# A change to a kernel

A Trainium2 kernel in raw Bass. Each change is traced through the code before it is run; then its result is given, and at the end why.

## The inputs

From the reference program:

~~~python
kernel_name = 'mk_early_fusion_d1_tok_img1024_r4_e2f5bb'
~~~

The reference program's inputs, by name, type and shape:

~~~text
x: float32 [64, 3, 128, 128]
txt: float32 [64, 77, 256]
L0_tok_pixel_masks: float32 [4, 1, 168, 168]
L0_tok_conv_w: float32 [256, 3, 14, 14]
L0_tok_class_emb: float32 [256]
L0_tok_la_ln_q_g: float32 [256]
L0_tok_la_ln_q_b: float32 [256]
L0_tok_la_wq: float32 [256, 256]
L0_tok_la_ln_kv_g: float32 [256]
L0_tok_la_ln_kv_b: float32 [256]
L0_tok_la_wkv: float32 [256, 512]
L0_tok_la_proj_w: float32 [256, 256]
L0_tok_la_proj_b: float32 [256]
L0_tok_ga_ln_q_g: float32 [256]
L0_tok_ga_ln_q_b: float32 [256]
L0_tok_ga_wq: float32 [256, 256]
L0_tok_ga_ln_kv_g: float32 [256]
L0_tok_ga_ln_kv_b: float32 [256]
L0_tok_ga_wkv: float32 [256, 512]
L0_tok_ga_proj_w: float32 [256, 256]
L0_tok_ga_proj_b: float32 [256]
L0_tok_mod_w: float32 [256, 256]
L0_tok_mod_b: float32 [256]
L0_attn_w_qkv: float32 [768, 256]
L0_attn_w_proj: float32 [256, 256]
L0_attn_b_proj: float32 [256]
L0_attn_q_gamma: float32 [16]
L0_attn_q_beta: float32 [16]
L0_attn_k_gamma: float32 [16]
L0_attn_k_beta: float32 [16]
L0_ffn_W_lin: float32 [256, 256]
L0_ffn_b_lin: float32 [256]
L0_ffn_gate_w: float32 [8, 256]
L0_ffn_left: float32 [8, 256, 4]
L0_ffn_right: float32 [8, 4, 256]
~~~

## The kernel

This version passes the check below. Parts that the changes do not touch are left out, as marked.

~~~python
import numpy as np
import concourse.bass as bass
import concourse.mybir as mybir
from contextlib import ExitStack
F32 = mybir.dt.float32
F32R = mybir.dt.float32r
BF16 = mybir.dt.bfloat16
ALU = mybir.AluOpType
ACT = mybir.ActivationFunctionType
AX_X = mybir.AxisListType.X
P = 128
C = 256
CC = C // P
IMAGES = 64
PATCH = 14
GRID = 3
WINDOWS = GRID * GRID
CELLS = GRID * GRID
TXT = 77
SEQ = WINDOWS + 1 + TXT
ALL_W = IMAGES * WINDOWS
PIXELS = 3 * PATCH * PATCH
KROWS = 120
KCH = -(-PIXELS // KROWS)
STEP_B = 13
STEP_W = STEP_B * WINDOWS
STEPS = -(-IMAGES // STEP_B)
WIN = [min(STEP_W, ALL_W - STEP_W * s) for s in range(STEPS)]
LH, LD = 8, 32
LOAD_CELLS = 3
HEADS, HD = 16, 16
GB = 4
GROUPS = IMAGES // GB
GT = GB * SEQ
TILES = 3
TP = GT // TILES
QUADS = HEADS // 4
ROW = 32
SP = SEQ + 1
EXPERTS, RANK = 8, 4
LR = EXPERTS * RANK
FFN_N = C + LR + EXPERTS
ROWS = ['la_proj_b', 'class_emb', 'ga_ln_q_g', 'ga_ln_q_b', 'ga_proj_b', 'mod_b', 'b_proj', 'b_lin']
TOKEN_ROWS = 6
COLS = ['la_ln_q_g', 'la_ln_kv_g', 'ga_ln_kv_g', 'la_ln_q_b', 'la_ln_kv_b', 'ga_ln_kv_b', 'mod_b', 'class_emb', 'ga_proj_b']
def counted(engine, semaphore, start=0):
    n = [start]
    def link(instruction):
        n[0] = n[0] + 1
        instruction.then_inc(semaphore, 1)
        engine.wait_ge(semaphore, n[0])
        return instruction
    return link
class Split:
    def __init__(self, hi, lo):
        self.hi, self.lo = hi, lo
    def chunks(self, pick, n=CC):
        return Split([pick(self.hi, c) for c in range(n)], [pick(self.lo, c) for c in range(n)])
class Constants:
    def __init__(self, nc, ctx):
        def sb(name, shape, dt=F32):
            return ctx.enter_context(nc.sbuf_tensor(name, shape, dt))
        self.ident = sb("ident", [P, P])
# ... lines 64 to 71 left out
        self.ones = sb("ones", [P, P])
# ... lines 73 to 79 left out
        self.patT = sb("patT", [P, CC, ALL_W])
# ... lines 81 to 83 left out
        self.S = {n: ctx.enter_context(nc.semaphore("k_" + n)) for n in names.split()}
        self.w_in = ctx.enter_context(nc.semaphore("k_w_in"))
        loads = "wc_in cols_in wl_in wq_in rows_in wg_in wt_in x_in0 x_in1 x_in2 st_rows0 st_rows1 st_txt"
        moves = "h_in0 h_in1 h_in2 h_in3 xT_in0 xT_in1 v_in0 v_in1 k_in00 k_in01 k_in10 k_in11"
        self.loads = {n: ctx.enter_context(nc.semaphore("l_" + n)) for n in (loads + " " + moves).split()}
        self.stored = [ctx.enter_context(nc.semaphore(f"stored{t}")) for t in range(TILES)]
    def place_raw(self, raw):
        self.raw = [raw[:, :, 0:2 * C], raw[:, :, 2 * C:3 * C]]
        self.uncentred = self.raw + [self.w_f[:]]
    def load_tables(self, nc, sp, io):
        sp.dma_start(self.b_proj[:], io['rows'][TOKEN_ROWS].unsqueeze(0).broadcast_to([P, C])
                     ).then_inc(self.S['rope_in'], 16)
        sp.dma_start(self.rope_in[:], io['rope']).then_inc(self.S['rope_in'], 16)
        sp.dma_start(self.rope_g[:], io['rope_g'].unsqueeze(0).broadcast_to([TP, 8, HD])).then_inc(self.S['rope_in'], 16)
    LOADS = 3 + 1 + TILES + 1
    def load_weights(self, nc, sp, io):
        sources = (io['w_qkv'][:, 0:2 * C], io['w_qkv'][:, 2 * C:3 * C], io['w_ffn'], io['w_proj'])
        for w, source in zip(self.uncentred + [self.w_p[:]], sources):
            sp.dma_start(w, source.rearrange("(k p) n -> p k n", p=P)).then_inc(self.w_in, 16)
        sp.wait_ge(self.S['zeroed'], 1)
        for t in range(TILES):
            sp.dma_start(self.right[LR * t:LR * (t + 1), t], io['right']).then_inc(self.w_in, 16)
        sp.dma_start(self.right[TILES * LR:TILES * LR + 1], io['rows'][TOKEN_ROWS + 1:TOKEN_ROWS + 2].unsqueeze(1).broadcast_to(
            [1, TILES, C])).then_inc(self.w_in, 16)
    def fill_early(self, nc, pool, link):
        link(nc.gpsimd.memset(self.ones[:], 1.0))
        link(nc.gpsimd.memset(self.mean_row[:], 1.0 / C))
        link(nc.gpsimd.memset(self.eps5[:], 1e-5))
        link(nc.gpsimd.memset(self.ident[:], 0.0))
        nc.gpsimd.affine_select(out=self.ident[:], in_=self.ident[:], compare_op=ALU.not_equal, fill=1.0, base=0,
                                pattern=[[-1, P]], channel_multiplier=1).then_inc(self.S['filled'], 1)
        nc.gpsimd.memset(self.right[:], 0.0).then_inc(self.S['zeroed'], 1)
    def fill_late(self, nc, pool, link):
        link(nc.gpsimd.memset(self.ident_b[:], 0.0))
        link(nc.gpsimd.affine_select(out=self.ident_b[:], in_=self.ident_b[:], compare_op=ALU.not_equal, fill=1.0,
                                     base=0, pattern=[[-1, P]], channel_multiplier=1))
        link(nc.gpsimd.memset(self.earlier[:], 1.0))
        link(nc.gpsimd.affine_select(out=self.earlier[:], in_=self.earlier[:], compare_op=ALU.is_gt, fill=0.0, base=0,
                                     pattern=[[1, EXPERTS], [-1, EXPERTS]], channel_multiplier=0))
# ... lines 123 to 129 left out
    def column_means(self, nc, pe, n, p_mm):
        w = self.uncentred[n]
        if n == 0:
            pe.wait_ge(self.w_in, 16 * self.LOADS)
        for c in range(CC):
            mm = nc.tensor.matmul(p_mm[:, 0:w.shape[2]], self.mean_row[:], w[:, c], start=(c == 0), stop=(c == CC - 1))
        mm.then_inc(self.S['w_mm'], 1)
# ... lines 137 to 149 left out
    def high(self, nc, act, n):
        w, raw = (self.w_qk, self.w_v)[n], self.raw[n]
        act.wait_ge(self.S['w_sub'], CC * (n + 1))
        if n == 0:
            act.wait_ge(self.S['w_ok'], CC)
        nc.scalar.copy(w.hi[:].bitcast(F32R), raw).then_inc(self.S['w_high'], 1)
    def low(self, nc, pool, n):
        w, raw = (self.w_qk, self.w_v)[n], self.raw[n]
        pool.wait_ge(self.S['w_high'], n + 1)
        nc.gpsimd.tensor_tensor(w.lo[:].bitcast(F32R), raw, w.hi[:], ALU.subtract).then_inc(self.S['w_low'], 1)
    def tables(self, nc, dve, link):
        dve.wait_ge(self.S['rope_in'], 48)
        shape = [TP, TILES, 2, HD]
        cos, sin = (self.rope_in[:, :, n].unsqueeze(2).broadcast_to(shape) for n in range(2))
        g = [self.rope_g[:, 2 * n:2 * n + 2].unsqueeze(1).broadcast_to(shape) for n in range(4)]
        nc.vector.tensor_tensor(self.tabs[:, 0], cos, g[0], ALU.mult)
        nc.vector.tensor_tensor(self.tabs[:, 1], sin, g[1], ALU.mult)
        nc.vector.tensor_tensor(self.rope_s[:], sin, g[3], ALU.mult)
        link(nc.vector.tensor_tensor(self.tabs[:, 2], cos, g[2], ALU.mult))
        nc.vector.tensor_tensor(self.tabs[:, 2], self.tabs[:, 2], self.rope_s[:], ALU.add).then_inc(self.S['tab_ok'], 1)
def table(text):
    return [(name, int(k), int(time)) for name, k, time in (step.split('.') for step in text.split())]
def play(windows, window_step, groups, group_step):
    turns = [(WINDOW_PERIOD * s + time, window_step, name, s, k) for s in range(STEPS) for name, k, time in windows]
    turns += [(GROUP_START + GROUP_PERIOD * g + time, group_step, name, g, k) for g in range(GROUPS) for name, k, time in groups]
    for _, step, name, n, k in sorted(turns, key=lambda turn: turn[0]):
        step(name, n, k)
def take(engine, freed, banks, semaphore, n):
    seen = []
    for bank in banks:
        if bank in freed and freed[bank] not in seen:
            seen.append(freed[bank])
            engine.wait_ge(*freed[bank])
        freed[bank] = (semaphore, n)
def wait(engine, semaphore, n):
    if n > 0:
        engine.wait_ge(semaphore, n)
WINDOW_ACT = table("""xhi.0.-129 xhi.1.-79 xhi.2.-48 pe.0.-34 xhi.3.-7 pe.1.3 xhi.4.7 xT.0.30 pe.2.34 xhi.5.78 xT.1.85 xT.2.89 pe.3.93
                pe.4.97 xhi.6.101 kv.0.109 xhi.7.115 xT.3.133 xhi.8.146 pe.5.153 kv.1.160 xT.4.167 kv.2.175
                kv.3.210 pe.6.216 xT.5.220 xT.6.249 pe.7.252 pe.8.270 kv.4.281 kv.5.313 xT.7.320 rstd.0.331
                xT.8.348 redT.0.352 red_rs.0.373 kv.6.418 kv.7.441 kv.8.447 exp.0.534 aggT.0.669 loT.0.712
                patT.0.741 lo_rs.0.745 g_exp.0.806 ga.0.881""")
WINDOW_DVE = table("""stats.0.-10 stats.1.48 xlo.0.55 stats.2.89 xlo.1.105 xlo.2.110 stats.3.147 xlo.3.162 xlo.4.172 stats.4.176
                stats.5.183 stats.6.224 xlo.5.231 xlo.6.257 stats.7.304 stats.8.310 red_var.0.331 xlo.7.338
                redb.0.342 xlo.8.375 q.0.380 q_kb.0.384 prod.0.400 score.0.427 prod.1.437 score.1.467 prod.2.477
                score.2.498 s_max.0.517 att.0.538 sum.0.593 sum.1.638 lo.0.695 lo_var.0.700 patch.0.730 gv.0.752
                g_m.0.774 g_att.0.818 gw.0.866 cls.0.960""")
WINDOW_PE = table("""conv.0.-55 conv.1.-26 conv.2.6 xT.0.24 xT.1.41 conv.3.45 xT.2.63 conv.4.72 kv.0.90 xT.3.120 xT.4.122 conv.5.125
                kv.1.143 kv.2.158 conv.6.172 xT.5.190 kv.3.193 conv.7.207 conv.8.225 xT.6.243 kv.4.246 kv.5.263
                xT.7.277 kv.6.289 xT.8.324 redT.0.345 q.0.368 kv.7.395 kv.8.430 aggT.0.663 proj.0.683 loT.0.707
                mod.0.718 patT.0.736 gv.0.738 gT.0.769 gB.0.850 ga.0.872 cl.0.910""")
WINDOW_POOL = table("""xlo.0.-120 xlo.1.-71 xlo.2.-39 xlo.3.2 xlo.4.16 red.1.31 red.2.40 xlo.5.86 red.3.101 red.4.110 xlo.6.118
                xlo.7.133 xlo.8.194 red.5.209 red.6.221 red.7.258 red.8.275 vw.0.551 vw.1.566 vw.2.582""")
WINDOW_SP = table("""x.0.-398 x.1.-64 x.2.-30 rows.0.736 cls.0.970""")
WINDOW_PERIOD = 403
PIECES = CELLS // LOAD_CELLS
X_SLOTS, XS_SLOTS, PE_SLOTS, XT_SLOTS, KV_SLOTS = 3, 3, 4, 3, 6
GV = C + LH
def patch_tokens(nc, io, consts, h_dram, sem):
    with ExitStack() as ctx:
        def sb(name, shape, dt=F32):
            return ctx.enter_context(nc.sbuf_tensor(name, shape, dt))
        def row(name):
            return rows[:, ROWS.index(name), :]
        def col(name):
            return cols[:, COLS.index(name)]
        ident, eps5 = consts.ident, consts.eps5
# ... lines 217 to 222 left out
        bias_q, bias_kv, bias_g = sb("bias_q", [P, C]), sb("bias_kv", [P, 2 * C]), sb("bias_g", [P, GV])
# ... lines 224 to 226 left out
        lnv, rstd = sb("lnv", [P, 2, CELLS]), sb("rstd", [P, 2, CELLS])
        red, redT = sb("red", [P, 2, C]), sb("redT", [P, CC, STEP_W])
        r_st, r_mv, r_ln, r_rs = sb("r_st", [P, 6]), sb("r_mv", [P, 2]), sb("r_ln", [P, 1]), sb("r_rs", [P, 1])
        q, q_k, q_kb = sb("q", [P, 2, C]), sb("q_k", [P, C]), sb("q_kb", [P, 2, LH])
        score, attn = sb("score", [P, 2, CELLS, LH]), sb("attn", [P, 2, CELLS, LH])
        smax, ssum = sb("smax", [P, LH]), sb("ssum", [P, LH])
        agg, agg_2, aggT = sb("agg", [P, C]), sb("agg_2", [P, C]), sb("aggT", [P, CC, STEP_W])
        redb, lo, loT = sb("redb", [P, C]), sb("lo", [P, C]), sb("loT", [P, CC, STEP_W])
        l_st, l_mv, l_ln, l_rs = sb("l_st", [P, 6]), sb("l_mv", [P, 2]), sb("l_ln", [P, 1]), sb("l_rs", [P, 1])
        patch = sb("patch", [P, 2, C])
        gv, gw = sb("gv", [P, GV]), sb("gw", [P, C])
        g_e, g_max, g_sum = sb("wg_e", [LH, STEP_B, WINDOWS]), sb("wg_max", [LH, STEP_B]), sb("wg_sum", [LH, STEP_B])
        gaT = sb("gaT", [P, CC, ROW])
        cls_out = sb("cls_out", [STEP_B, 2, C])
        kv = sb("kv", [P, KV_SLOTS, LOAD_CELLS, 2 * C])
# ... lines 242 to 255 left out
        p_conv = ctx.enter_context(nc.psum_tensor("p_conv", [P, 2, 2 * C], F32))
        p_xT = ctx.enter_context(nc.psum_tensor("p_xT", [P, 2, 4, P], F32))
        p_kv = ctx.enter_context(nc.psum_tensor("p_kv", [P, 2, 2 * C], F32))
        p_T = ctx.enter_context(nc.psum_tensor("p_T", [P, 4, P], F32))
        p_mm = ctx.enter_context(nc.psum_tensor("p_mm", [P, 2 * C], F32))
        names = ("w_hi w_lo wkv_ok wq_ok wg_ok "
                 "wide b_mm b_out cls_dve cls_act cls_pe fill "
                 "xs_hi xs_lo conv pe_out stat rstd xT xT_out xT_lo kv_mm kv_out red red_var red_rs redT redT_out q_mm q_ok q_kb "
                 "prod score s_max s_exp att vw agg aggT aggT_out proj redb lo lo_var lo_rs loT loT_out mod patch patT patT_out "
                 "gv_mm gv gT g_m g_exp g_att gB gw ga ga_out cl cls_ok").split()
        S = {**{n: sem(n) for n in names}, **consts.loads}
        x_in = [S[f"x_in{n}"] for n in range(X_SLOTS)]
        st_rows = [S[f"st_rows{n}"] for n in range(2)]
        st_txt = S['st_txt']
        PREPARED = 3
        CENTRE_PE, CENTRE_DVE = (3, 5, 6), (3, 4, 6)
        CLASS_PE, CLASS_DVE = ((1, 2), (1, 4), (1, 6)), ((0, 6), (1, 0), (1, 4), (1, 6))
        TXT_AT = [(2, 1), (2, 2), (3, 0), (3, 1)]
        def cell(s, n):
            m, piece, c = WIN[s], PIECES * s + n // LOAD_CELLS, n % LOAD_CELLS
            return m, CELLS * s + n, xcols[:, piece % X_SLOTS, :, c * m:(c + 1) * m]
        def ring(s, j):
            return (PIECES * s + j) % KV_SLOTS
        def heads(view):
            return view.rearrange("p n (h d) -> p n h d", h=LH)
        def sync(sp):
            h_rows = h_dram.rearrange("(b s) c -> b s c", s=SEQ)
            def weight(w, name, signal, c0=0, c1=None):
                sp.dma_start(w, io[name][:, c0:c1].rearrange("(k p) n -> p k n", p=w.shape[0])).then_inc(S[signal], 16)
            def step(name, s, k):
                M, half = WIN[s], s % 2
                if name == 'x':
                    q = PIECES * s + k
                    m = LOAD_CELLS * M
                    wait(sp, S['xs_lo'], LOAD_CELLS * (q - X_SLOTS + 1))
                    if s == 0 and k == 0:
                        weight(w_conv_raw, 'conv_w', 'wc_in')
# ... lines 293 to 325 left out
            def fill_pick():
                nc.gpsimd.memset(pick[:], 1.0).then_inc(S['fill'], 1)
                pool.wait_ge(S['fill'], 2)
                nc.gpsimd.affine_select(out=pick[:], in_=pick[:], compare_op=ALU.is_ge, fill=0.0, base=0,
                                        pattern=[[-WINDOWS, STEP_B]], channel_multiplier=1).then_inc(S['fill'], 1)
                pool.wait_ge(S['fill'], 3)
                nc.gpsimd.affine_select(out=pick[:], in_=pick[:], compare_op=ALU.is_ge, fill=0.0, base=WINDOWS - 1,
                                        pattern=[[WINDOWS, STEP_B]], channel_multiplier=-1).then_inc(S['fill'], 1)
# ... lines 334 to 371 left out
        def scalar(act, link):
            def widen(n):
                for c in range(CC):
                    nc.scalar.activation(beta_wide[:, n, c], consts.ones[:], ACT.Identity, scale=cols[:, 3 + n, c:c + 1])
                    last = nc.scalar.activation(gamma_wide[:, n, c], consts.mean_row[:], ACT.Identity, scale=cols[:, n, c:c + 1])
                last.then_inc(S['wide'], 1)
            def rstd_of(var, tmp, out, bias, scale=1.0):
                link(nc.scalar.activation(tmp, var, ACT.Ln, bias=bias, scale=scale))
                return nc.scalar.activation(out, tmp, ACT.Exp, scale=-0.5)
# ... lines 381 to 385 left out
            def step(name, s, k):
# ... lines 387 to 395 left out
                if name == 'pe':
                    act.wait_ge(S['conv'], n + 1)
                    if n >= PE_SLOTS:
                        old = n - PE_SLOTS
                        act.wait_ge(S['stat'], old + 1)
                        act.wait_ge(S['xT'], old + 1)
                        act.wait_ge(S['red'], (CELLS - 1) * (old // CELLS) + max(old % CELLS, 1))
                    nc.scalar.copy(pe[0:M, n % PE_SLOTS], p_conv[0:M, n % 2, 0:C]).then_inc(S['pe_out'], 1)
                    if s == 0 and k == 0:
# ... lines 405 to 413 left out
                    if s == 1 and k == 2:
                        act.wait_ge(S['cls_pe'], 1)
                        nc.scalar.copy(cls_T[:], p_T[:, 0:CC]).then_inc(S['cls_act'], 1)
                if name == 'xT':
                    act.wait_ge(S['xT'], n + 1)
                    wait(act, S['kv_mm'], n - XT_SLOTS + 1)
                    nc.scalar.copy(xT.hi[:, n % XT_SLOTS, :, 0:M].bitcast(F32R), p_xT[:, n % 2, 0:CC, 0:M]).then_inc(S['xT_out'], 1)
                if name == 'kv':
                    if n == 0:
                        act.wait_ge(S['w_lo'], 1)
                    act.wait_ge(S['kv_mm'], n + 1)
                    if k % LOAD_CELLS == 0:
                        wait(act, S['agg'], (n // LOAD_CELLS - KV_SLOTS) // PIECES + 1)
                    nc.scalar.copy(kv[0:M, ring(s, k // LOAD_CELLS), k % LOAD_CELLS], p_kv[0:M, n % 2]).then_inc(S['kv_out'], 1)
                if name == 'rstd':
                    act.wait_ge(S['stat'], CELLS * (s + 1))
                    wait(act, S['att'], s - 1)
                    rstd_of(mv[0:M, half, :, 1], lnv[0:M, half], rstd[0:M, half], eps5[0:M, 0:1]).then_inc(S['rstd'], 1)
                if name == 'red_rs':
# ... lines 433 to 435 left out
                if name == 'redT':
                    act.wait_ge(S['redT'], s + 1)
                    wait(act, S['q_mm'], s)
                    nc.scalar.copy(redT[:, :, 0:M], p_T[:, 0:CC, 0:M]).then_inc(S['redT_out'], 1)
                    if s == PREPARED - 1:
                        for part in range(2):
                            consts.high(nc, act, part)
                if name == 'exp':
                    act.wait_ge(S['s_max'], s + 1)
                    nc.scalar.activation(attn[0:M, half], attn[0:M, half], ACT.Exp).then_inc(S['s_exp'], 1)
                if name == 'aggT':
                    act.wait_ge(S['aggT'], s + 1)
                    wait(act, S['proj'], s)
                    nc.scalar.copy(aggT[:, :, 0:M], p_T[:, 0:CC, 0:M]).then_inc(S['aggT_out'], 1)
                if name == 'lo_rs':
                    act.wait_ge(S['lo_var'], s + 1)
                    wait(act, S['gv'], s)
                    rstd_of(l_mv[0:M, 1:2], l_ln[0:M], l_rs[0:M], eps5[0:M, 0:1]).then_inc(S['lo_rs'], 1)
                if name == 'loT':
                    act.wait_ge(S['loT'], s + 1)
                    wait(act, S['mod'], s)
                    wait(act, S['gv_mm'], s)
                    nc.scalar.copy(loT[:, :, 0:M], p_T[:, 0:CC, 0:M]).then_inc(S['loT_out'], 1)
# ... lines 459 to 469 left out
        def vector(dve, link):
            def moments(x, st, m_v, signal):
                link(nc.vector.bn_stats(st, x))
                nc.vector.bn_aggr(m_v, st).then_inc(S[signal], 1)
            def scale_and_centre(w, n, mean, signal):
                for c in range(CC):
                    nc.vector.scalar_tensor_tensor(w[:, c], w[:, c], cols[:, n, c:c + 1], mean, ALU.mult,
                                                   ALU.subtract).then_inc(S[signal], 1)
            def prepare_kv(part):
                if part == 0:
                    dve.wait_ge(S['b_mm'], 1)
                    scale_and_centre(w_kv_raw, 1, p_kv[:, 1], 'wkv_ok')
                    nc.vector.tensor_copy(bias_kv[:], p_kv[:, 0]).then_inc(S['b_out'], 1)
                if part == 1:
                    dve.wait_ge(S['w_hi'], 2)
                    nc.vector.tensor_tensor(w_kv.lo[:].bitcast(F32R), w_kv_raw[:], w_kv.hi[:], ALU.subtract).then_inc(S['w_lo'], 1)
            def prepare_q():
                dve.wait_ge(S['b_mm'], 2)
                nc.vector.tensor_scalar(bias_q[:], p_mm[:, 0:C], C ** -0.5, None, ALU.mult)
                scale_and_centre(w_q, 0, p_mm[:, C:2 * C], 'wq_ok')
# ... lines 490 to 514 left out
            def step(name, s, k):
# ... lines 516 to 546 left out
                if name == 'q_kb':
                    dve.wait_ge(S['q_ok'], s + 1)
                    wait(dve, S['q_kb'], s)
                    link(nc.vector.tensor_tensor(q_k[0:M], q[0:M, half], bias_kv[0:M, 0:C], ALU.mult))
                    nc.vector.reduce_sum(q_kb[0:M, half], q_k[0:M].rearrange("p (h d) -> p h d", h=LH), AX_X).then_inc(S['q_kb'], 1)
                if name == 'prod':
                    dve.wait_ge(S['q_ok'], s + 1)
                    dve.wait_ge(S['kv_out'], CELLS * s + LOAD_CELLS * (k + 1))
                    part = kv[0:M, ring(s, k), :, 0:C]
                    nc.vector.tensor_tensor(part, part, q[0:M, half].unsqueeze(1).broadcast_to([M, LOAD_CELLS, C]),
                                            ALU.mult).then_inc(S['prod'], 1)
                if name == 'score':
                    dve.wait_ge(S['prod'], PIECES * s + k + 1)
                    nc.vector.reduce_sum(score[0:M, half, LOAD_CELLS * k:LOAD_CELLS * (k + 1)], heads(kv[0:M, ring(s, k), :, 0:C]),
                                         AX_X).then_inc(S['score'], 1)
                if name == 's_max':
                    shape = [M, CELLS, LH]
                    dve.wait_ge(S['score'], PIECES * (s + 1))
                    dve.wait_ge(S['rstd'], s + 1)
                    dve.wait_ge(S['q_kb'], s + 1)
                    wait(dve, S['vw'], PIECES * (s - 1))
                    a = attn[0:M, half]
                    link(nc.vector.tensor_tensor(a, score[0:M, half], rstd[0:M, half].unsqueeze(2).broadcast_to(shape), ALU.mult))
                    link(nc.vector.tensor_tensor(a, a, q_kb[0:M, half].unsqueeze(1).broadcast_to(shape), ALU.add))
                    link(nc.vector.reduce_max(smax[0:M], a.rearrange("p n h -> p h n"), AX_X))
                    nc.vector.tensor_tensor(a, a, smax[0:M].unsqueeze(1).broadcast_to(shape), ALU.subtract).then_inc(S['s_max'], 1)
                    dve.wait_ge(S['s_max'], s + 1)
                if name == 'att':
                    shape = [M, CELLS, LH]
                    a = attn[0:M, half]
                    dve.wait_ge(S['s_exp'], s + 1)
                    link(nc.vector.reduce_sum(ssum[0:M], a.rearrange("p n h -> p h n"), AX_X))
                    link(nc.vector.reciprocal(ssum[0:M], ssum[0:M]))
                    link(nc.vector.tensor_tensor(a, a, ssum[0:M].unsqueeze(1).broadcast_to(shape), ALU.mult))
                    nc.vector.tensor_tensor(a, a, rstd[0:M, half].unsqueeze(2).broadcast_to(shape), ALU.mult).then_inc(S['att'], 1)
                if name == 'sum':
                    cells = kv[0:M, ring(s, 0):ring(s, 0) + PIECES, :, C:2 * C].rearrange("p j n c -> p c (j n)")
                    dve.wait_ge(S['vw'], PIECES * s + k + 2)
                    if k == 0:
                        wait(dve, S['aggT'], s)
                        link(nc.vector.reduce_sum(agg[0:M], cells[:, :, 0:2 * LOAD_CELLS], AX_X))
                        link(nc.vector.tensor_tensor(agg[0:M], agg[0:M], bias_kv[0:M, C:2 * C], ALU.add))
                    if k == 1:
                        link(nc.vector.reduce_sum(agg_2[0:M], cells[:, :, 2 * LOAD_CELLS:], AX_X))
                        nc.vector.tensor_tensor(agg[0:M], agg[0:M], agg_2[0:M], ALU.add).then_inc(S['agg'], 1)
                if name == 'redb':
                    if s == 0:
                        dve.wait_ge(S['wg_in'], 48)
                    dve.wait_ge(S['red'], (CELLS - 1) * (s + 1))
                    wait(dve, S['lo'], s)
                    nc.vector.scalar_tensor_tensor(redb[0:M], red[0:M, half], 1.0 / CELLS, row('la_proj_b')[0:M], ALU.mult,
                                                   ALU.add).then_inc(S['redb'], 1)
                if name == 'lo':
                    dve.wait_ge(S['proj'], s + 1)
                    dve.wait_ge(S['redb'], s + 1)
                    wait(dve, S['loT'], s)
                    wait(dve, S['lo_var'], s)
                    nc.vector.tensor_tensor(lo[0:M], p_mm[0:M, 0:C], redb[0:M], ALU.add).then_inc(S['lo'], 1)
                if name == 'lo_var':
                    dve.wait_ge(S['lo'], s + 1)
                    wait(dve, S['lo_rs'], s)
                    moments(lo[0:M], l_st[0:M], l_mv[0:M], 'lo_var')
                if name == 'patch':
                    dve.wait_ge(S['mod'], s + 1)
                    wait(dve, st_rows[half], 32 * (s // 2))
                    wait(dve, S['patT'], s - 1)
                    nc.vector.tensor_tensor(patch[0:M, half], p_mm[0:M, 0:C], row('mod_b')[0:M], ALU.add).then_inc(S['patch'], 1)
                if name == 'gv':
                    dve.wait_ge(S['gv_mm'], s + 1)
                    dve.wait_ge(S['lo_rs'], s + 1)
                    wait(dve, S['gT'], s)
                    wait(dve, S['gw'], s)
                    nc.vector.scalar_tensor_tensor(gv[0:M], p_mm[0:M, 0:GV], l_rs[0:M, 0:1], bias_g[0:M], ALU.mult,
                                                   ALU.add).then_inc(S['gv'], 1)
                if name == 'g_m':
                    dve.wait_ge(S['gT'], s + 1)
# ... lines 623 to 649 left out
        def tensor(pe_, freed):
            def use(bank, semaphore, n):
                take(pe_, freed, (bank,), semaphore, n)
            def mm(out, lhs, rhs):
                for c, (a, b) in enumerate(zip(lhs, rhs)):
                    mm_ = nc.tensor.matmul(out, a, b, start=(c == 0), stop=(c == len(lhs) - 1))
                return mm_
            def mm_split(out, lhs, rhs):
                parts = [(lhs.hi, rhs.hi), (lhs.hi, rhs.lo), (lhs.lo, rhs.hi)]
                return mm(out, [x.bitcast(F32R) for a, _ in parts for x in a], [x.bitcast(F32R) for _, b in parts for x in b])
            def transpose(out, x, M):
                for c in range(CC):
                    mm_ = nc.tensor.transpose(out[:, c, 0:M], x[:, c * P:(c + 1) * P], ident[0:M, 0:M])
                return mm_
            def chunks(w):
                return [w[:, c] for c in range(CC)]
            def bias_and_mean(n, bias, mean, w):
                pe_.wait_ge(S['wide'], (1, 0, 2).index(n) + 1)
                mm(bias, chunks(beta_wide[:, n]), chunks(w))
                mm(mean, chunks(gamma_wide[:, n]), chunks(w)).then_inc(S['b_mm'], 1)
            def prepare_kv():
                use('K0', S['b_out'], 1)
                use('K1', S['wkv_ok'], CC)
                pe_.wait_ge(S['wl_in'], 16)
                bias_and_mean(1, p_kv[:, 0], p_kv[:, 1], w_kv_raw)
            def prepare_q():
                use('M', S['wq_ok'], CC)
                pe_.wait_ge(S['wq_in'], 16)
                bias_and_mean(0, p_mm[:, 0:C], p_mm[:, C:2 * C], w_q)
# ... lines 679 to 697 left out
            def step(name, s, k):
# ... lines 699 to 726 left out
                if name == 'redT':
                    use('T', S['redT_out'], s + 1)
                    pe_.wait_ge(S['red'], (CELLS - 1) * (s + 1))
                    transpose(p_T, red[0:M, half], M).then_inc(S['redT'], 1)
                if name == 'q':
                    use('M', S['q_ok'], s + 1)
                    if s == 0:
                        pe_.wait_ge(S['wq_ok'], CC)
                    pe_.wait_ge(S['redT_out'], s + 1)
                    mm(p_mm[0:M, 0:C], [redT[:, c, 0:M] for c in range(CC)], chunks(w_q)).then_inc(S['q_mm'], 1)
                if name == 'aggT':
                    use('T', S['aggT_out'], s + 1)
                    pe_.wait_ge(S['agg'], s + 1)
                    transpose(p_T, agg[0:M], M).then_inc(S['aggT'], 1)
                if name == 'proj':
                    use('M', S['lo'], s + 1)
                    if s == 0:
                        pe_.wait_ge(S['wt_in'], 48)
                    pe_.wait_ge(S['aggT_out'], s + 1)
                    mm(p_mm[0:M, 0:C], [aggT[:, c, 0:M] for c in range(CC)], chunks(w_proj)).then_inc(S['proj'], 1)
                if name == 'loT':
                    use('T', S['loT_out'], s + 1)
                    pe_.wait_ge(S['lo'], s + 1)
                    transpose(p_T, lo[0:M], M).then_inc(S['loT'], 1)
                if name == 'mod':
                    use('M', S['patch'], s + 1)
                    pe_.wait_ge(S['loT_out'], s + 1)
                    mm(p_mm[0:M, 0:C], [loT[:, c, 0:M] for c in range(CC)], chunks(w_mod)).then_inc(S['mod'], 1)
                if name == 'gv':
                    use('M', S['gv'], s + 1)
                    if s == 0:
                        pe_.wait_ge(S['wg_ok'], CC)
                    pe_.wait_ge(S['loT_out'], s + 1)
                    mm(p_mm[0:M, 0:GV], [loT[:, c, 0:M] for c in range(CC)], chunks(w_g)).then_inc(S['gv_mm'], 1)
                if name == 'patT':
                    use('T', S['patT_out'], s + 1)
                    pe_.wait_ge(S['patch'], s + 1)
                    transpose(p_T, patch[0:M, half], M).then_inc(S['patT'], 1)
                if name == 'gT':
                    use('T', S['g_m'], s + 1)
                    pe_.wait_ge(S['gv'], s + 1)
                    nc.tensor.transpose(p_T[0:LH, 0, 0:M], gv[0:M, C:GV], ident[0:M, 0:M]).then_inc(S['gT'], 1)
                if name == 'gB':
                    use('T', S['gw'], s + 1)
# ... lines 771 to 790 left out
GROUP_ACT = table("""xhi.0.-161 rstd_a.0.-141 sq.0.-52 rstd_r.0.-1 sq.1.5 v.0.56 v.1.61 rstd_r.1.86 qkT.0.94
# ... lines 792 to 795 left out
GROUP_DVE = table("""stats.0.-397 stats.1.-348 stats.2.-342 eps.0.-316 rotate.0.-45 ss.0.-17 rotate.1.12 ss.1.53 rotate.2.146
# ... lines 797 to 799 left out
GROUP_PE = table("""qk.0.-70 qk.1.-13 v.0.39 qkT.0.81 qk.2.107 qkT.1.168 v.1.198 qkT.2.261 peak.0.265 mT.0.300 scores.0.309
# ... lines 801 to 804 left out
GROUP_POOL = table("""xc.0.-330 xlo.0.-130 add.0.-27 scale.0.6 shift.0.17 add.1.113 scale.1.126 shift.1.137 add.2.163
                scale.2.230 shift.2.241 hb.0.385 hb.1.650 hb.2.657 base.0.893 above.0.918 base.1.953 base.2.968""")
GROUP_SP = table("""cols.0.-564 rows.0.-500 values.0.96 place.0.191 place.1.275 values.1.323 store.0.1103 store.1.1107 store.2.1265""")
GROUP_PERIOD, GROUP_START = 288, 2100
H_SLOTS = 4
QR_KR_SET, MX_SET, VP_SET, TW_SET = 2, 3, 4, 5
LORA_TILES = [(0, 1), (2,)]
K_COLS = [(0, 2 * TP), (2 * TP, GT)]
V_TILES = [(0, 1), (2,)]
SEGMENTS = [[(b, t, max(SEQ * b, TP * t), min(SEQ * (b + 1), TP * (t + 1))) for b in range(GB) for t in tiles
             if max(SEQ * b, TP * t) < min(SEQ * (b + 1), TP * (t + 1))] for tiles in V_TILES]
V_PARTS = [sorted({n for n, part in enumerate(SEGMENTS) for segment in part if segment[0] == b}) for b in range(GB)]
def attention_ffn(nc, io, consts, h_dram, out_flat, sem, W):
    with ExitStack() as ctx:
        def sb(name, shape, dt=F32):
            return ctx.enter_context(nc.sbuf_tensor(name, shape, dt, side='right'))
        def ps(name, shape, dt=F32):
            return ctx.enter_context(nc.psum_tensor(name, shape, dt))
        ident, ident_b, tabs, earlier, pick_row = consts.ident, consts.ident_b, consts.tabs, consts.earlier, consts.pick_row
# ... lines 824 to 832 left out
        t1, t2 = sb("t1", [TP, 2, 2 * C]), sb("t2", [TP, 2, 2 * C])
        qkT = sb("qkT", [P, 2, 4, GT])
        qr = sb("qr", [P, 2, QUADS, GT + 2])
        kr = sb("kr", [P, 2, QUADS, GT + 2])
        mx = sb("mx", [SEQ, 2, 4, ROW], BF16)
        mxT = sb("mxT", [P, 2, SEQ], BF16)
        vp = sb("vp", [SEQ, 2, GB, 2 * HD, HEADS])
        vt = sb("vt", [TP, 2, TILES, C])
        twT = sb("twT", [TILES * LR + 1, TP])
        prT = sb("prT", [SEQ, 2, 4, QUADS * SEQ])
        oT = sb("oT", [P, 2, 4, SEQ])
        rd = sb("rd", [SEQ, HEADS])
        on = sb("on", [SEQ, 2, C])
# ... lines 846 to 858 left out
        p_o = ps("p_o", [P, 512])
        p_n = ps("p_n", [P, 512])
        p_c = ps("p_c", [P, 512])
        BANKS = {'A': ('V0',), 'S': ('V1', 'X0', 'X1', 'K0'), 'O': ('K1',), 'N': ('T',), 'C': ('M',)}
        CONVS, ROWS_OUT = CELLS * STEPS, 32
# ... lines 864 to 868 left out
        S = {n: sem("b_" + n) for n in names}
# ... lines 870 to 877 left out
        def by_head(view):
            return view.rearrange("p (k h d) -> p k h d", k=2, d=HD)
        def table(n, t):
            return tabs[:, n, t].unsqueeze(2).broadcast_to([TP, 2, HEADS, HD])
        def images(view):
            return view.rearrange("p c (b s) -> p c b s", b=GB)
        def last_step(g):
            return (GB * (g + 1) - 1) // STEP_B
# ... lines 886 to 928 left out
        def gpsimd(pool, link):
            ready = counted(pool, S['set_0'])
            def clear():
                for part in (qr, kr, mx):
                    ready(nc.gpsimd.memset(part[:], 0.0))
                ready(nc.gpsimd.memset(vp[:, :, :, HD:], 1.0))
                ready(nc.gpsimd.memset(twT[TILES * LR:TILES * LR + 1], 1.0))
            def step(name, g, k):
                half, b = g % 2, (3 * g + k) % 2
                if name == 'xc':
                    n = GB * WINDOWS
                    pool.wait_ge(W['patT_out'], last_step(g) + 1)
                    pool.wait_ge(W['cls_ok'], last_step(g) + 1)
                    if g == 0:
# ... lines 943 to 960 left out
                if name == 'shift':
                    nc.gpsimd.tensor_tensor(by_head(t1[:, b]), by_head(t1[:, b]), table(2, k), ALU.add).then_inc(S['rope_ok'], 1)
                if name == 'hb':
                    if k == 0:
                        pool.wait_ge(h_in[g % H_SLOTS], 16 * (g // H_SLOTS + 1))
                    if g == 0 and k == 0:
                        pool.wait_ge(W['agg'], STEPS)
                        pool.wait_ge(consts.S['rope_in'], 48)
                    wait(pool, S['h2_ok'], 3 * (g - 1) + k + 1)
                    nc.gpsimd.tensor_tensor(hb[:, k], h[:, g % H_SLOTS, k], consts.b_proj[0:TP], ALU.add).then_inc(S['hb_ok'], 1)
                if name == 'base':
                    wait(pool, S['ffn_out'], 3 * g + k + 1)
                    nc.gpsimd.tensor_tensor(h2[:, half, k], h2[:, half, k], f[:, half, k, 0:C], ALU.add).then_inc(S['fb_ok'], 1)
                if name == 'above':
                    wait(pool, S['pairs'], g + 1)
                    shape = [TP, TILES, EXPERTS, EXPERTS]
                    link(nc.gpsimd.tensor_tensor(g_eq[:], g_eq[:], earlier[:].unsqueeze(1).broadcast_to(shape), ALU.mult))
                    nc.gpsimd.tensor_tensor(g_gt[:], g_gt[:], g_eq[:], ALU.add).then_inc(S['rank_in'], 1)
            return step, clear
        def scalar(act, link):
            def step(name, g, k):
# ... lines 982 to 1019 left out
                if name == 'mT':
                    wait(act, S['mT'], n4)
                    nc.scalar.copy(mxT[:, k % 2], p_s[:, 0, 0:SEQ]).then_inc(S['mT_out'], 1)
                if name == 'exp':
                    wait(act, S['s_mm'], n4)
                    if n4 == 1:
                        act.wait_ge(W['agg'], STEPS)
                    wait(act, S['pv'], n4 - 2)
                    nc.scalar.activation(prT[:, k % 2], p_s[0:SEQ, :, 0:QUADS * SEQ], ACT.Exp,
                                         scale=HD ** -0.5).then_inc(S['s_exp'], 1)
                if name == 'oT':
                    wait(act, S['pv'], n4)
                    wait(act, S['oN'], n4 - 2)
                    nc.scalar.copy(oT[:, k % 2], p_o[:, 0:4 * SEQ].rearrange("p (c q) -> p c q", c=4)).then_inc(S['o_out'], 1)
                if name == 'oB':
                    wait(act, S['oB'], n4)
                    if k == 0:
                        wait(act, S['proj'], 3 * (g - 1))
                    nc.scalar.copy(onT[:, half, :, SEQ * k:SEQ * (k + 1)],
                                   p_n[:, 0:CC * SP].rearrange("p (c q) -> p c q", c=CC)[:, :, 0:SEQ]).then_inc(S['oB_out'], 1)
# ... lines 1040 to 1151 left out
        def tensor(pe, freed):
            def use(bank, semaphore, n):
                take(pe, freed, BANKS[bank], semaphore, n)
            def mm(out, lhs, rhs):
                for c, (a, b) in enumerate(zip(lhs, rhs)):
                    mm_ = nc.tensor.matmul(out, a, b, start=(c == 0), stop=(c == len(lhs) - 1))
                return mm_
            def mm_split(out, lhs, rhs):
                parts = [(lhs.hi, rhs.hi), (lhs.hi, rhs.lo), (lhs.lo, rhs.hi)]
                return mm(out, [x_.bitcast(F32R) for a, _ in parts for x_ in a], [x_.bitcast(F32R) for _, b in parts for x_ in b])
            def step(name, g, k):
                half, b = g % 2, (3 * g + k) % 2
                n3, n4 = 3 * g + k + 1, GB * g + k + 1
                def rows(part, j, a, n):
                    return part[ROW * j:ROW * (j + 1), half, a, k * SEQ:k * SEQ + n]
# ... lines 1167 to 1187 left out
                if name == 'peak':
# ... lines 1189 to 1191 left out
                    for a in range(QUADS):
                        for j in range(4):
                            mm_ = nc.tensor.matmul(p_s[0:SEQ, j, a * SP:(a + 1) * SP], rows(qr, j, a, SEQ).bitcast(F32R),
                                                   rows(kr, j, a, SP).bitcast(F32R), start=True, stop=True,
                                                   skip_group_check=True)
                    mm_.then_inc(S['s_peak'], 1)
                if name == 'mT':
                    if n4 == 1:
                        pe.wait_ge(consts.S['filled'], 2)
                    pe.wait_ge(S['s_max'], n4)
                    nc.tensor.matmul(p_s[:, 0, 0:SEQ], mx[:, k % 2].rearrange("p j e -> p (j e)"),
                                     ident_b[0:SEQ, 0:SEQ], start=True, stop=True).then_inc(S['mT'], 1)
                if name == 'scores':
                    pe.wait_ge(S['mT_out'], n4)
                    for a in range(QUADS):
# ... lines 1207 to 1210 left out
                        for j in range(4):
                            mm_ = nc.tensor.matmul(p_s[0:SEQ, j, a * SEQ:(a + 1) * SEQ], rows(kr, j, a, SEQ),
                                                   rows(qr, j, a, SEQ), start=False, stop=True, skip_group_check=True)
                    mm_.then_inc(S['s_mm'], 1)
                if name == 'pv':
                    use('O', S['o_out'], n4)
                    pe.wait_ge(S['s_exp'], n4)
                    if n4 == 1:
                        pe.wait_ge(S['set_0'], VP_SET)
                    for n in V_PARTS[k]:
                        pe.wait_ge(v_in[n], 16 * len(SEGMENTS[n]) * (g + 1))
                    for a in range(QUADS):
                        for j in range(4):
                            mm_ = nc.tensor.matmul(p_o[ROW * j:ROW * (j + 1), a * SEQ:(a + 1) * SEQ],
                                                   vp[:, half, k, :, 4 * a + j],
                                                   prT[:, k % 2, j, a * SEQ:(a + 1) * SEQ], start=True, stop=True)
                    mm_.then_inc(S['pv'], 1)
                if name == 'oN':
                    use('N', S['o_norm'], n4)
                    pe.wait_ge(S['o_out'], n4)
                    for c in range(4):
                        mm_ = nc.tensor.transpose(p_n[0:SEQ, c * P:(c + 1) * P], oT[:, k % 2, c], ident[:])
                    mm_.then_inc(S['oN'], 1)
                if name == 'oB':
                    use('N', S['oB_out'], n4)
                    pe.wait_ge(S['o_norm'], n4)
                    for c in range(CC):
                        mm_ = nc.tensor.transpose(p_n[:, c * SP:c * SP + SEQ], on[:, k % 2, c * P:(c + 1) * P],
                                                  ident[0:SEQ, 0:SEQ])
                    mm_.then_inc(S['oB'], 1)
                if name == 'proj':
                    use('C', S['h2_ok'], n3)
                    if g == 0 and k == 0:
                        pe.wait_ge(consts.w_in, 16 * consts.LOADS)
                        pe.wait_ge(consts.S['w_sub'], 3 * CC)
                    pe.wait_ge(S['oB_out'], GB * g + min(k + 1, GB - 1) + 1)
                    mm(p_c[0:TP, 0:C], [onT[:, half, c, TP * k:TP * (k + 1)] for c in range(CC)],
                       [w_p[:, c] for c in range(CC)]).then_inc(S['proj'], 1)
                if name == 'yT':
                    use('C', S['yT_out'], n3)
# ... lines 1251 to 1275 left out
def build(nc, io, out):
    h_dram = nc.dram_tensor("h_tokens", [IMAGES * SEQ, C], F32).ap()
    with ExitStack() as ctx:
        def sem(name):
            return ctx.enter_context(nc.semaphore(name))
        consts = Constants(nc, ctx)
# ... lines 1282 to 1285 left out
        def _(sp):
            play(WINDOW_SP, windows[0](sp), GROUP_SP, groups[0](sp))
            for t in range(TILES):
                sp.wait_ge(consts.stored[t], 16 * GROUPS)
        @block.gpsimd
        def _(pool):
            link = counted(pool, consts.S['pool_1'])
            group_step, clear = groups[1](pool, link)
            play(WINDOW_POOL, windows[1](pool, link, clear), GROUP_POOL, group_step)
        @block.scalar
        def _(act):
            act.preload_act_table_set("natural_log_exp_and_others")
            link = counted(act, consts.S['act_1'])
            play(WINDOW_ACT, windows[2](act, link), GROUP_ACT, groups[2](act, link))
        @block.vector
        def _(dve):
            link = counted(dve, consts.S['dve_1'])
            play(WINDOW_DVE, windows[3](dve, link), GROUP_DVE, groups[3](dve, link))
        @block.tensor
        def _(pe):
            freed = {}
            play(WINDOW_PE, windows[4](pe, freed), GROUP_PE, groups[4](pe, freed))
# ... lines 1308 to 1315 left out
        part = x[:, STEP_W * s:STEP_W * s + m, :].transpose(0, 2, 1)
# ... lines 1317 to 1341 left out
def kernel(**inputs):
    import concourse.bacc as bacc
    from concourse.bass_utils import run_bass_kernel_spmd
    arrays = arrays_of(inputs)
    nc = bacc.Bacc("TRN2", target_bir_lowering=False, num_devices=1)
    io = {k: nc.dram_tensor("in_" + k, v.shape, mybir.dt.from_np(v.dtype), kind="ExternalInput").ap()
          for k, v in arrays.items()}
    out = nc.dram_tensor("out", (IMAGES, SEQ, C), F32, kind="ExternalOutput").ap()
    build(nc, io, out)
    r = run_bass_kernel_spmd(nc, [{"in_" + k: v for k, v in arrays.items()}], core_ids=[0])
    return r.results[0]["out"]
~~~

## The check

Each version is built for the chip and then run in the instruction-level simulator with its race detector on. The run must end, and the outputs must be finite and agree with the reference within bounds. A version can fail by a data race, a semaphore race, a deadlock, NaN or inf, wrong values, a read of memory that it has not written, or a refusal by the build. The simulator fills memory that was never written with NaN and refuses most reads of bytes that still belong to an earlier tile.

## Change 1, to the kernel above

~~~diff
--- before.py
+++ after.py
@@ -836,7 +836,7 @@
         kr = sb("kr", [P, 2, QUADS, GT + 2])
         mx = sb("mx", [SEQ, 2, 4, ROW], BF16)
         mxT = sb("mxT", [P, 2, SEQ], BF16)
-        vp = sb("vp", [SEQ, 2, GB, 2 * HD, HEADS])
+        vp = sb("vp", [SEQ, 2, GB, HD + 1, HEADS])
         vt = sb("vt", [TP, 2, TILES, C])
         twT = sb("twT", [TILES * LR + 1, TP])
         prT = sb("prT", [SEQ, 2, 4, QUADS * SEQ])
@@ -1221,7 +1221,7 @@
                         pe.wait_ge(v_in[n], 16 * len(SEGMENTS[n]) * (g + 1))
                     for a in range(QUADS):
                         for j in range(4):
-                            mm_ = nc.tensor.matmul(p_o[ROW * j:ROW * (j + 1), a * SEQ:(a + 1) * SEQ],
+                            mm_ = nc.tensor.matmul(p_o[ROW * j:ROW * j + HD + 1, a * SEQ:(a + 1) * SEQ],
                                                    vp[:, half, k, :, 4 * a + j],
                                                    prT[:, k % 2, j, a * SEQ:(a + 1) * SEQ], start=True, stop=True)
                     mm_.then_inc(S['pv'], 1)
~~~

### Trace

1. Hunk one: `vp` goes from `[SEQ, 2, GB, 2 * HD, HEADS]` to `[SEQ, 2, GB, HD + 1, HEADS]`, so dim 3 goes from 32 to 17. Later right-side SBUF tensors move. Hunk two: the `pv` output goes from partitions `32j:32j+32` to `32j:32j+17` in `p_o`, bank key 'O' = K1. No semaphore is altered.

2. Shapes at `pv`. The stationary `vp[:, half, k, :, 4 * a + j]` is [87, 17] with element step 16. The moving `prT[:, k % 2, j, a * SEQ:(a + 1) * SEQ]` is [87, 87]. The output is 17 partitions by 87 columns. The starts 0, 32, 64 and 96 remain legal column tiles, and j=3 ends at 113. Neither operand is bitcast to F32R. a=3 ends at column 348, under 512. Operand and output agree on 17, so this is legal.

3. Who fills `vp`? `memset(vp[:, :, :, HD:], 1.0)` now covers only index 16, the ones column. Indices 0..15 come from the `values` DMA in `sync`, which is left out; `pe.wait_ge(v_in[n], 16 * len(SEGMENTS[n]) * (g + 1))` gates it. `clear` still makes the same increments: three memsets of qr, kr, mx, then vp, making `VP_SET` = 4, then twT, 5. The 17 rows the matmul takes are all written.

4. Who reads the dropped rows? `nc.scalar.copy(oT[:, k % 2], p_o[:, 0:4 * SEQ]...)` still reads all 128 partitions. Partitions 17..31, 49..63, 81..95 and 113..127 are no longer written by `pv`. Are they never-written bytes, and so NaN? The BANKS map puts `p_o` on K1, the bank of `p_kv[:, 1]`. Window `kv` matmuls wrote `p_kv[0:M, 1]` with M = 117, or 108 in the last step (576 - 468). That leaves partitions 117..127.

5. Partitions 117..127: `bias_and_mean(1, p_kv[:, 0], p_kv[:, 1], w_kv_raw)` writes `p_kv[:, 1]` on all 128 partitions and 512 columns, from `gamma_wide`, whose source `mean_row` is also used for a full-partition output. Every byte of columns 0..347 therefore holds finite data before the first `oT`. The bytes are stale, but written. A refusal over old ownership would have to come from a tile framework's release; these are raw PSUM tensors on the same bank.

6. Is the stale read ordered? The Trainium skill's TensorE page says MATMULs start and complete in program order. The `kv` matmuls come before `pv` on that queue: the last has time 4·403 + 447 = 2059 for the ACT copy, before group 0's start at 2100. `wait(act, S['pv'], n4)` follows the last `pv` matmul, so it covers the `kv` writes too. Step 4's suspicion ends with no race.

7. Do the stale values reach the output? `oN` transposes `oT[:, k % 2, c]` with `ident[:]`, so partition 32j+17+i becomes column 32j+17+i of its own 128-column block. Finite stale values stay in those columns, and zero identity entries keep them out of others. The normalisation lines are left out. `rd` is [SEQ, HEADS], one denominator per head, and `on` has 16 columns per head, which fits indices 0..15 plus one sum. Index 16 is still a real sum of probabilities. Use of any index above 16 cannot be seen.

8. PSUM bits: `start=True` clears bits on the bank and quadrant, not data, as the PSUM page of the Trainium skill states. All `pv` matmuls are single and overwrite, so no sum depends on bits set for rows 17..31.

9. Moved SBUF. `vp` shrinks by 2·4·15·16·4 = 7680 bytes per partition. Does a later right-side tensor now meet live window data? With X the old start of `vp` and allocation downward from the right, `vt` (6144 bytes) lands at X+1536..X+7680 and `twT` at X+1032..X+1536. Both lie inside the old `vp` range, part of which `clear` could already write. `prT` (11136 bytes) spans X-10104..X+1032, over the low end of old `vp`, old `vt`, `twT` and its own range; its first write waits `act.wait_ge(W['agg'], STEPS)`. `oT`, `rd` and `on` fall within old `prT` and follow `exp`. Tensors at lines 846-858 also move up and cannot be checked; `hb` carries `pool.wait_ge(W['agg'], STEPS)`.

10. Weighing. The riskiest new access is the `oT` copy of rows no longer written. It is closed by the full-partition mean matmul into `p_kv[:, 1]` plus the `pv` wait. Residual risk lies in a refusal of old-owner bytes, an unseen reader of indices above 16, and unseen moved buffers. The forecast is a pass.

Verdict before the run: it passes the check (chance of passing: 62 in 100).

### Result

The version read memory that it had not written, or went out of bounds.

~~~text
RuntimeError: Attempt to read data for psum tensor p_o (id: 8) accessed memory that's potentially conflicting with
  - p_kv (line 258, 
~~~

## Trying a fix

The message, cut after `p_kv (line 258, `, says that a read of `p_o` met bytes that still count as `p_kv`'s. The printed full-height reader of `p_o` is the `oT` copy, `p_o[:, 0:4 * SEQ]`. Hunk two makes each `pv` matmul write 17 partitions instead of 32, so 15 of each strip of 32 (17..31, 49..63, 81..95, 113..127) never pass to `p_o`. They keep what window `kv` and `bias_and_mean` left in K1; step 5 wrongly limited that refusal to tile frameworks. Narrowing the copy would leave `oT` rows unwritten, and `oN` transposes all 128. A repair must give `p_o` every partition of columns 0..347 once, finite, after K1 is free. Doing that on TensorE before the first `pv` matmuls needs no new semaphore and keeps both hunks.

~~~diff
--- before.py
+++ after.py
@@ -1218,4 +1218,6 @@
                     if n4 == 1:
                         pe.wait_ge(S['set_0'], VP_SET)
+                        for a in range(QUADS):
+                            nc.tensor.matmul(p_o[:, a * SEQ:(a + 1) * SEQ], ident[:], ident[:, 0:SEQ], start=True, stop=True)
                     for n in V_PARTS[k]:
                         pe.wait_ge(v_in[n], 16 * len(SEGMENTS[n]) * (g + 1))
~~~

Four identity products fill all 128 partitions of columns 0..347 with zeros and ones, after `use('O', ...)` has waited for K1's last reader. TensorE order puts them before `pv`, whose `start=True` matmuls overwrite the 17 useful rows; the final `pv` increment covers both. No count changes. The other rows stay finite through `oN`. What may still show is a left-out normalisation reading beyond index 16, or a buffer moved by the smaller `vp`. A pass is more likely than not. Chance of passing: 70 in 100.

The patched version passed the check.

The run confirms that once `p_o` owns all its rows the check passes, with the smaller `vp` and the 17-row output kept; it was not run on a chip. The patch cures the fault at the cost of four extra matmuls before the first `pv` ones. That `use('O', ...)` waits for K1's last window reader rests on the window's `kv` turn on TensorE, which is left out; the passing run reported no race there. "A repair must give `p_o` every partition" is too strong: only the 60 dropped ones needed it, and `oN` could perhaps be narrowed together with the copy instead (not run; the lines that read `oN`'s output are left out).

## Why change 1 failed

The rule comes from the check: the simulator "refuses most reads of bytes that still belong to an earlier tile". Raw PSUM tensors that share a bank fall under it too, and a wait does not change whose bytes they are.

Before the change, the sixteen matmuls of one `pv` turn wrote all 128 partitions over every column that the copy reads, so nothing of the earlier tensor was left in those columns.

On a chip the stale values would be finite, and the printed transposes keep them in columns of their own. The lines that consume `p_n` after `oN` are left out, so harm there is unsettled (not run).

The trace in hindsight. Step 5 went wrong. It closed the stale rows with "A refusal over old ownership would have to come from a tile framework's release; these are raw PSUM tensors on the same bank." That was assumed: the check's description makes no exception for raw tensors. The printed `BANKS` entry `'O': ('K1',)`, the 17-row output and the full-height copy were enough to forecast the refusal. "Stale, but written" answers the NaN test only.

Step 6 settles order, which was never the issue.

In step 9, `twT` is 116 * 4 = 464 bytes, not 504, so without padding `prT` would end at X+1072; the conclusion there is unaffected. Step 10 repeated the error of step 5 when it called the `oT` copy closed by the mean matmul and the `pv` wait; it named the old-owner refusal but ranked it as residual. Its other two doubts, a reader of indices above 16 and the moved buffers, brought no failure in the patched version, which keeps the smaller `vp`.

To carry over. When a write is narrowed in memory that two tensors share, such as a matmul's output in a PSUM bank, compare its rows and columns with those of every later read. Most reads of bytes that only the earlier tensor wrote are refused by this simulator, even if the bytes hold finite data and every wait is in place.
